# A change to a kernel

A Trainium2 kernel in raw Bass. Each change is traced through the code before it is run; then its result is given, and at the end why.

## The inputs

From the reference program:

~~~python
kernel_name = 'mk_conv_seq_d2_conv_nhwc512_r4_d6e3ec'
~~~

The reference program's inputs, by name, type and shape:

~~~text
x: float32 [8, 32, 32, 128]
L0_conv_ln_scale: float32 [128]
L0_conv_ln_bias: float32 [128]
L0_conv_w_qkv: float32 [128, 384]
L0_conv_b_qkv: float32 [384]
L0_conv_w_out: float32 [128, 128]
L0_conv_b_out: float32 [128]
L1_conv_Win: float32 [128, 128]
L1_conv_b_in: float32 [128]
L1_conv_Wq: float32 [128, 128]
L1_conv_Wk: float32 [128, 128]
L1_conv_Wv: float32 [128, 128]
L1_conv_g1: float32 [128]
L1_conv_be1: float32 [128]
L1_conv_g2: float32 [128]
L1_conv_be2: float32 [128]
L1_conv_Wf1: float32 [128, 256]
L1_conv_bf1: float32 [256]
L1_conv_Wf2: float32 [256, 128]
L1_conv_bf2: float32 [128]
L1_conv_Wout: float32 [128, 128]
L1_conv_bout: float32 [128]
~~~

## The kernel

This version passes the check below. Parts that the changes do not touch are left out, as marked.

~~~python
import concourse.bass as bass
from concourse import mybir
from contextlib import ExitStack
P = 128
IMAGES, SIDE, C = 8, 32, 128
T = SIDE * SIDE
TILES = T // P
HALF = 512
HEADS, HD = 8, 16
PAIRS = HEADS // 2
PARTS = 3
MROW = PARTS * HD
STEPS = PAIRS * TILES
POOL = 4
GRID = SIDE // POOL
POS = GRID * GRID
TOPK = 16
FF = 2 * C
SCALE = HD ** -0.5
SAFE_SQUARES = 60 / SCALE * 2 / 1.02
LN0_EPS, LN1_EPS = 1e-6, 1e-3
RSQRT_MAGIC = float(0x5F3759DF)
AT_LN0, AT_XT, AT_TOKX, AT_XN, AT_Q, AT_K, AT_V = 4, (2, 3), (6, 7), (10, 11), (12, 13), (14, 15), (16, 18)
AT_BOUND, AT_FLAG = (20, 21, 22, 23), 26
AT_AT, AT_TOK, AT_T, AT_Q1, AT_PK, AT_SC, AT_RT, AT_RB = 2, 3, 6, 7, 9, 10, 15, 16
AT_SEL, AT_S2, AT_PT, AT_TOK2, AT_TT2, AT_T2, AT_FF, AT_OUT = 18, 19, 22, 23, 24, 26, 27, 30
AT_VA = (15, 18, 26)
BEFORE = 17
AFTER = 38
FIRST_TURNS = BEFORE
TURNS_0 = PAIRS - 1 + BEFORE
TURNS = PAIRS + BEFORE
KQ_TURN = 11
V_TURN = 14
BEFORE_STEPS = 21
AFTER_STEPS = 43
def two_layers(nc, x, ln_scale, ln_bias, w_qkv, b_qkv, w_out, b_out, Win, b_in, Wq, Wk, Wv, g1, be1, g2, be2,
               Wf1, bf1, Wf2, bf2, Wout, bout, out):
    fp32, f32r, bf16, i32 = mybir.dt.float32, mybir.dt.float32r, mybir.dt.bfloat16, mybir.dt.int32
    ALU = mybir.AluOpType
    ACT = mybir.ActivationFunctionType
    AX = mybir.AxisListType
# ... lines 43 to 45 left out
    with ExitStack() as ctx:
        def sb(name, shape, dt=fp32):
            return ctx.enter_context(nc.sbuf_tensor(name, shape, dt))
        def sem(name):
            return ctx.enter_context(nc.semaphore(name))
        wqkv_s, wo_s, win_s = sb("wqkv_s", [P, 3 * C]), sb("wo_s", [P, C]), sb("win_s", [P, C])
        wq1_s, wkv1_s, wf1_s = sb("wq1_s", [P, C]), sb("wkv1_s", [P, 2 * C]), sb("wf1_s", [P, FF])
        wf2_s, wout_s = sb("wf2_s", [P, 2, C]), sb("wout_s", [P, C])
        cols = sb("cols", [P, 12])
# ... lines 55 to 59 left out
        w2o = sb("w2o", [P, 2, C])
        tok_bias, out_bias = sb("tok_bias", [P, C]), sb("out_bias", [P, C])
# ... lines 62 to 69 left out
        peak, above, flag = sb("peak", [HEADS, 8]), sb("above", [P, 1]), sb("flag", [1, 1], i32)
# ... lines 71 to 92 left out
        tok2, tok2T = sb("tok2", [P, TILES, C]), sb("tok2T", [P, T])
        hT, Y = sb("hT", [P, 2, T]), sb("Y", [P, TILES, C])
        S = ctx.enter_context(nc.psum_tensor("S", [P, 2, T], fp32))
        O = ctx.enter_context(nc.psum_tensor("O", [P, HALF], fp32))
        A = ctx.enter_context(nc.psum_tensor("A", [P, HALF], fp32))
        BC = [ctx.enter_context(nc.psum_tensor(f"BC{i}", [P, HALF], fp32)) for i in range(2)]
# ... lines 99 to 103 left out
        a_filled, a_drained = sem("a_filled"), sem("a_drained")
        b_filled = [sem("b_filled"), sem("c_filled")]
        b_drained = [sem("b_drained"), sem("c_drained")]
        ln0_ready, xn_ready, that_ready = sem("ln0_ready"), sem("xn_ready"), sem("that_ready")
        before_done = sem("before_done")
        att_done = sem("att_done")
        after_done = sem("after_done")
        squares_ready = sem("squares_ready")
        tokx_moved = sem("tokx_moved")
        va_ready = sem("va_ready")
        stack_in = [sem(f"stack_in{j}") for j in range(PAIRS)]
        mrow_in = sem("mrow_in")
        max_filled, max_drained, mneg_ready, max_turned = sem("max_filled"), sem("max_drained"), sem("mneg_ready"), sem("max_turned")
        scores_ready, probs_ready, pv_done, o_copied = sem("scores_ready"), sem("probs_ready"), sem("pv_done"), sem("o_copied")
        e2_exp, e2_ready = sem("e2_exp"), sem("e2_ready")
        pooled_ready, hot_ready = sem("pooled_ready"), sem("hot_ready")
        out_done = sem("out_done")
        sp_passed, pool_passed, pe_passed, dve_passed = sem("sp_passed"), sem("pool_passed"), sem("pe_passed"), sem("dve_passed")
        STACK_DMAS = 2 * (2 * PARTS + 1)
        MAX_TILES = HEADS * TILES
        WEIGHT_DMAS = 8 + 12 + 3
        def next_turn(turns):
            turns[1] += 1
            return turns[0] + turns[1]
        def half(t, h):
            return t[:, h * HALF:(h + 1) * HALF]
        def tiles4(t, h):
            return t[:, 4 * h:4 * h + 4, :]
        def flat4(t, h):
            return tiles4(t, h).rearrange("p a c -> p (a c)")
        block = ctx.enter_context(nc.Block())
        @block.sync
        def _(sp):
            def load_x(n):
                if not (isinstance(n, int) and n == 0):
                    sp.wait_ge(xn_ready, n)
                    sp.wait_ge(before_done, n * BEFORE_STEPS)
                src = x_v[n] if isinstance(n, int) else x_v[bass.ds(n, 1)].rearrange("o p t c -> (o p) t c")
                sp.dma_start(X[:, :, :], src).then_inc(x_in, 16)
            def stack(n, j, turns_before):
                sp.wait_ge(a_drained, turns_before)
                if not (isinstance(n, int) and n == 0):
                    sp.wait_ge(scores_ready, 2 * STEPS * (n - 1) + 2 * TILES * (j + 1))
                for a in range(2):
                    r = HD * (2 * j + a)
                    for part, (q, k) in enumerate(((qh, kh), (qh, kl), (ql, kh))):
                        d = 64 * a + HD * part
                        sp.dma_start(Qs[d:d + HD, j, :].bitcast(fp32), q[r:r + HD, :].bitcast(fp32)).then_inc(stack_in[j], 16)
                        sp.dma_start(Ks[d:d + HD, 2 * j + a, :].bitcast(fp32), k[r:r + HD, :].bitcast(fp32)).then_inc(stack_in[j], 16)
                    d = 64 * a + MROW
                    sp.dma_start(Qs[d:d + 1, j, :].bitcast(fp32), no_maximum[:, :]).then_inc(stack_in[j], 16)
            def row_maximum(n):
                sp.wait_ge(mneg_ready, n + 1)
                for h in range(HEADS):
                    r = 64 * (h % 2) + MROW
                    sp.dma_start(Qs[r:r + 1, h // 2, :].rearrange("o (t q) -> o t q", t=TILES).bitcast(fp32),
                                 mneg[h * TILES:(h + 1) * TILES, :].bitcast(fp32)).then_inc(mrow_in, 16)
            def store(n):
                sp.wait_ge(b_drained[1], (n + 1) * (AFTER // 2))
                dst = out_v[n] if isinstance(n, int) else out_v[bass.ds(n, 1)].rearrange("o p t c -> (o p) t c")
                sp.dma_start(dst, Y[:, :, :]).then_inc(out_done, 16)
            for dst, src in ((wqkv_s[:, :], w_qkv), (wo_s[:, :], w_out), (win_s[:, :], Win), (wq1_s[:, :], Wq),
                             (wkv1_s[:, 0:C], Wk), (wkv1_s[:, C:2 * C], Wv), (wf1_s[:, :], Wf1),
                             (wf2_s[:, :, :], Wf2.rearrange("(a p) c -> p a c", a=2))):
                sp.dma_start(dst, src).then_inc(weights_in, 16)
            sp.dma_start(wout_s[:, :], Wout).then_inc(weights_in, 16)
            load_x(0)
            col = lambda v, s: v[s:s + C].rearrange("(p o) -> p o", o=1)
            for dst, (v, s) in zip((LNS, LNB, BQ, BK, G1, BE1, G2, BE2, cols[:, 8:9], cols[:, 9:10], BO),
                                   ((ln_scale, 0), (ln_bias, 0), (b_qkv, 0), (b_qkv, C), (g1, 0), (be1, 0), (g2, 0),
                                    (be2, 0), (bf1, 0), (bf1, C), (b_out, 0))):
                sp.dma_start(dst, col(v, s)).then_inc(weights_in, 16)
            sp.dma_start(BF2, col(bf2, 0)).then_inc(weights_in, 16)
            for i, (v, s) in enumerate(((b_qkv, 2 * C), (b_in, 0))):
                sp.dma_start(rows[:, i, :], v[s:s + C].partition_broadcast(P)).then_inc(weights_in, 16)
            sp.dma_start(rows[:, 2, :], bout.partition_broadcast(P)).then_inc(weights_in, 16)
            sp.wait_ge(consts, 9)
            sp.wait_ge(vsetup, 1)
            for h in range(HEADS):
                r = 64 * (h % 2) + MROW
                sp.dma_start(Ks[r:r + 1, h, :].bitcast(fp32), k_ones[:, :]).then_inc(stack_in[h // 2], 16)
            for j in range(PAIRS):
                stack(0, j, 10)
            def image(n, base, first=False, last=False):
                sp.wait_ge(a_drained, base)
                sp.sem_inc(sp_passed, 1)
                with sp.If(sp.value_load(flag[0:1, 0:1], min_val=0, max_val=HEADS) > 0):
                    row_maximum(n)
                with sp.Else():
                    sp.sem_inc(mrow_in, 16 * HEADS)
                k_turn = base + (0 if first else 1) + KQ_TURN
                if not last:
                    load_x(n + 1)
                    for j in range(PAIRS - 1):
                        stack(n + 1, j, k_turn)
                if not first:
                    store(n - 1)
                if not last:
                    stack(n + 1, PAIRS - 1, k_turn)
            image(0, FIRST_TURNS, first=True)
            with sp.Fori(1, IMAGES - 1) as n:
                image(n, FIRST_TURNS + TURNS_0 + (n - 1) * TURNS)
            image(IMAGES - 1, FIRST_TURNS + TURNS_0 + (IMAGES - 2) * TURNS, last=True)
            store(IMAGES - 1)
            sp.wait_ge(out_done, 16 * IMAGES)
        @block.gpsimd
        def _(pool):
            def wait(signal, value):
                pool.wait_ge(signal, value)
                pool.sem_inc(pool_passed, 1)
            def step(n, ins):
                ins.then_inc(consts, 1)
                pool.wait_ge(consts, n)
            step(1, pool.memset(ident[:, :], 0.0))
            step(2, pool.affine_select(out=ident[:, :], in_=ident[:, :], compare_op=ALU.not_equal, fill=1.0, base=0,
# ... lines 219 to 231 left out
            def normalise(dst, src, ln, ready, need, done):
                wait(ready, need)
                for t in range(TILES):
                    ins = pool.tensor_scalar(dst[:, t, :], src[:, t, :], ln[:, 0, t:t + 1], ln[:, 1, t:t + 1],
                                             ALU.subtract, ALU.mult)
                ins.then_inc(done, 1)
            def place_v(n, j, v_turn):
                wait(a_drained, v_turn)
                if not (isinstance(n, int) and n == 0):
                    wait(pv_done, STEPS * (n - 1) + TILES * (j + 1))
                pool.tensor_copy(Va[:, :, 2 * j:2 * j + 2, 0:HD],
                                 v_new[:, :, 2 * HD * j:2 * HD * (j + 1)].rearrange("p t (h d) -> p t h d", h=2))\
                    .then_inc(va_ready, 1)
            def square(n, k_turn):
                wait(a_drained, k_turn)
                for i, part in enumerate((qh, kh)):
                    ins = pool.tensor_tensor(squares[:, i, :], part[:, :].bitcast(fp32), part[:, :].bitcast(fp32), ALU.mult)
                ins.then_inc(squares_ready, 1)
            normalise(xn, X, ln0, ln0_ready, 1, xn_ready)
            square(0, 10)
            for j in range(PAIRS):
                place_v(0, j, 12)
            def image(n, base, first=False, last=False):
                v_turn = base + (0 if first else 1) + V_TURN
                if not first:
                    if not (isinstance(n, int) and n == 0):
                        place_v(n, PAIRS - 1, base)
                    wait(b_drained[1], (n - 1) * (AFTER // 2) + 2)
                wait(a_drained, base)
                pool.tensor_copy(tokx[:, :, :], tokx_new[:, :, :]).then_inc(tokx_moved, 1)
                if not last:
                    normalise(xn, X, ln0, ln0_ready, n + 2, xn_ready)
                    square(n + 1, v_turn - V_TURN + KQ_TURN)
                    place_v(n + 1, 0, v_turn)
                    place_v(n + 1, 1, v_turn)
                    place_v(n + 1, 2, v_turn)
# ... lines 268 to 272 left out
        def _(pe):
            def b_turn(n, k):
                b, before = k % 2, n * (AFTER // 2) + k // 2
                if not (isinstance(before, int) and before == 0):
                    pe.wait_ge(b_drained[b], before)
                return BC[b], b_filled[b]
            def b_ready(n, k):
                pe.wait_ge(b_drained[k % 2], n * (AFTER // 2) + k // 2 + 1)
            def a_turn(turns):
                k = next_turn(turns)
                if not (isinstance(k, int) and k == 1):
                    pe.wait_ge(a_drained, k - 1)
            def before_tasks(n, turns, s):
                if s in AT_XT:
# ... lines 287 to 289 left out
                    for t in range(4):
                        mm = pe.transpose(A[:, t * P:(t + 1) * P], X[:, 4 * h + t, :], ident[:, :])
                    mm.then_inc(a_filled, 1)
                if s in AT_TOKX:
                    a_turn(turns)
                    by_token(A, a_filled, [(xT, win_s[:, :])], AT_TOKX.index(s))
                if s in AT_XN:
# ... lines 297 to 299 left out
                    for t in range(4):
                        mm = pe.transpose(A[:, t * P:(t + 1) * P], xn[:, 4 * h + t, :], ident[:, :])
                    mm.then_inc(a_filled, 1)
                if s in AT_Q + AT_K:
                    c, h = (0, AT_Q.index(s)) if s in AT_Q else (C, AT_K.index(s))
                    a_turn(turns)
                    pe.matmul(A[:, :], wqkv_s[:, c:c + C], half(xnT, h), start=True, stop=True).then_inc(a_filled, 1)
                if s in AT_V:
                    a_turn(turns)
# ... lines 309 to 319 left out
            def row_maxima(n):
                for j in range(PAIRS):
                    pe.wait_ge(stack_in[j], 32 + 16 * STACK_DMAS * (n + 1))
                if not (isinstance(n, int) and n == 0):
                    pe.wait_ge(probs_ready, 2 * STEPS * n)
                for t in range(TILES):
                    for h in range(HEADS):
                        k = t * HEADS + h
                        if not (isinstance(n, int) and n == 0 and k < 2):
                            pe.wait_ge(max_drained, MAX_TILES * n + k - 1)
                        r = 64 * (h % 2)
                        for c in range(2):
                            mm = pe.matmul(S[:, k % 2, c * HALF:(c + 1) * HALF],
                                           Qs[r:r + MROW, h // 2, t * P:(t + 1) * P],
                                           Ks[r:r + MROW, h, c * HALF:(c + 1) * HALF], start=True, stop=True)
                        mm.then_inc(max_filled, 1)
                pe.wait_ge(max_drained, MAX_TILES * (n + 1))
                pe.sem_inc(pe_passed, 1)
                pe.transpose(S[0:MAX_TILES, 0, 0:P], mx[:, :], ident[:, :]).then_inc(max_turned, 1)
                pe.wait_ge(mneg_ready, n + 1)
                pe.wait_ge(mrow_in, 16 * HEADS * (n + 1))
            def scores(n, s, a):
                j, kb = s // TILES, s % TILES
                before = 2 * STEPS * n + 2 * s + a - 1
                if not (isinstance(before, int) and before <= 0):
                    pe.wait_ge(probs_ready, before)
                if kb == 0 and a == 0:
                    pe.wait_ge(stack_in[j], 32 + 16 * STACK_DMAS * (n + 1))
                for c in range(2):
                    mm = pe.matmul(S[:, a, c * HALF:(c + 1) * HALF], Ks[:, 2 * j + a, kb * P:(kb + 1) * P],
                                   Qs[:, j, c * HALF:(c + 1) * HALF], start=True, stop=True)
                mm.then_inc(scores_ready, 1)
            def weighted(n, s):
# ... lines 353 to 358 left out
                for a in range(2):
                    for c in range(2):
                        r = 32 * (2 * a + c)
                        mm = pe.matmul(O[r:r + 32, :], Va[:, kb, 2 * j + a, :], Pr[:, s % 2, a, c * HALF:(c + 1) * HALF],
                                       start=(kb == 0), stop=(kb == TILES - 1))
                mm.then_inc(pv_done, 1)
            def turn_o(n, j, turns):
                pe.wait_ge(o_copied, PAIRS * n + j + 1)
                a_turn(turns)
                for t in range(4):
                    mm = pe.transpose(A[:, t * P:(t + 1) * P], Ot[:, t * P:(t + 1) * P], ident[:, :])
                mm.then_inc(a_filled, 1)
            def turn4(bank, filled, src, h):
                for t in range(4):
                    mm = pe.transpose(bank[:, t * P:(t + 1) * P], src[:, 4 * h + t, :], ident[:, :])
                mm.then_inc(filled, 1)
            def by_token(bank, filled, pairs, h):
                for t in range(4):
                    c = (4 * h + t) * P
                    for i, (lhs, w) in enumerate(pairs):
                        mm = pe.matmul(bank[:, t * P:(t + 1) * P], lhs[:, c:c + P], w, start=(i == 0),
                                       stop=(i == len(pairs) - 1))
                mm.then_inc(filled, 1)
            def after_tasks(n, s, attn_turn):
                if s == AT_AT:
                    pe.wait_ge(a_drained, attn_turn)
                    for h in range(2):
                        turn4(*b_turn(n, h), attn, h)
# ... lines 387 to 394 left out
                if s == AT_Q1:
                    for h in range(2):
                        b_ready(n, 4 + h)
                        bank, filled = b_turn(n, 6 + h)
                        pe.matmul(bank[:, :], wq1_s[:, :], half(tT, h), start=True, stop=True).then_inc(filled, 1)
                if s == AT_PK:
                    pe.wait_ge(pooled_ready, n + 1)
                    bank, filled = b_turn(n, 8)
                    pe.matmul(bank[:, 0:POS], wkv1_s[:, 0:C], pooled[:, :], start=True, stop=True).then_inc(filled, 1)
                    bank, filled = b_turn(n, 9)
                    pe.matmul(bank[0:POS, 0:2 * C], pooled[:, :], wkv1_s[:, :], start=True, stop=True).then_inc(filled, 1)
                if AT_SC <= s < AT_SC + PAIRS:
                    j = s - AT_SC
# ... lines 408 to 411 left out
                    for h in range(2):
                        bank, filled = b_turn(n, 10 + 2 * j + h)
                        pe.matmul(bank[:, :], bd_all[:, 2 * j:2 * j + 2, :].rearrange("p a b -> p (a b)"), half(q1T, h),
                                  start=True, stop=True).then_inc(filled, 1)
                if s == AT_RT:
                    b_ready(n, 17)
                    bank, filled = b_turn(n, 18)
                    pe.sem_inc(pe_passed, 1)
                    pe.transpose(bank[0:1, 0:P], r1[:, :], ident[:, :]).then_inc(filled, 1)
                if s == AT_RB:
                    b_ready(n, 18)
                    bank, filled = b_turn(n, 19)
                    pe.matmul(bank[0:POS, 0:POS], ones_row[:, :], red[:, :], start=True, stop=True).then_inc(filled, 1)
                if s == AT_SEL:
                    pe.wait_ge(hot_ready, n + 1)
                    bank, filled = b_turn(n, 20)
                    pe.matmul(bank[:, 0:TOPK], pkv[:, 0:C], hot[:, 0, :], start=True, stop=True).then_inc(filled, 1)
                    bank, filled = b_turn(n, 21)
                    pe.matmul(bank[:, 0:C], hot[:, :, :].rearrange("p a b -> p (a b)"), pkv[:, C:2 * C],
                              start=True, stop=True).then_inc(filled, 1)
                if s == AT_S2:
                    b_ready(n, 20)
                    for h in range(2):
                        by_token(*b_turn(n, 22 + h), [(q1T, bd_k[:, :, :].rearrange("p a b -> p (a b)"))], h)
                if s == AT_PT:
                    pe.wait_ge(e2_ready, n + 1)
                    for h in range(2):
                        turn4(*b_turn(n, 24 + h), E2[:, :, :].rearrange("p (t h) k -> p t (h k)", t=TILES), h)
                if s == AT_TOK2:
                    for h in range(2):
                        b_ready(n, 24 + h)
                        by_token(*b_turn(n, 26 + h), [(E2T, bd_v[:, :, :].rearrange("p a b -> p (a b)"))], h)
                if s == AT_TT2:
                    for h in range(2):
                        b_ready(n, 26 + h)
                        turn4(*b_turn(n, 28 + h), tok2, h)
                if s == AT_T2:
                    pe.wait_ge(that_ready, 2 * n + 2)
                    for h in range(2):
                        turn4(*b_turn(n, 30 + h), that, h)
                if s in (AT_FF, AT_FF + 1):
                    f = s - AT_FF
                    for h in range(2):
                        b_ready(n, 30 + h)
                        bank, filled = b_turn(n, 32 + 2 * f + h)
                        pe.matmul(bank[:, :], wf1_s[:, f * C:(f + 1) * C], half(tT, h), start=True, stop=True)\
                            .then_inc(filled, 1)
                if s == AT_OUT:
                    for h in range(2):
                        b_ready(n, 34 + h)
                        by_token(*b_turn(n, 36 + h), [(tok2T, wout_s[:, :]), (hT[:, 0, :], w2o[:, 0, :]),
                                                      (hT[:, 1, :], w2o[:, 1, :])], h)
            pe.wait_ge(weights_in, 16 * (WEIGHT_DMAS + 1))
            pe.wait_ge(consts, 2)
            pe.transpose(A[:, 0:P], wo_s[:, :], ident[:, :])
            pe.transpose(A[:, P:2 * P], wf2_s[:, 0, :], ident[:, :])
            pe.transpose(A[:, 2 * P:3 * P], wf2_s[:, 1, :], ident[:, :]).then_inc(setup_filled, 1)
            pe.wait_ge(vsetup, 5)
            pe.matmul(BC[0][:, 0:C], wT[:, 0, :], win_s[:, :], start=True, stop=True)
            pe.matmul(BC[0][:, C:2 * C], wT[:, 1, :], wout_s[:, :], start=True, stop=True)
            pe.matmul(BC[0][:, 2 * C:3 * C], wT[:, 2, :], wout_s[:, :], start=True, stop=True).then_inc(setup_filled, 1)
            pe.matmul(BC[1][:, 0:C], vecB[:, 0, :], win_s[:, :], start=True, stop=True)
            pe.matmul(BC[1][:, C:2 * C], vecB[:, 1, :], wout_s[:, :], start=True, stop=True).then_inc(setup_filled, 1)
            pe.wait_ge(vsetup, 9)
            turns = [0, 0]
            for s in range(STEPS):
                before_tasks(0, turns, s)
            def image(n, base, first=False, last=False):
                pe.wait_ge(a_drained, base)
                pe.sem_inc(pe_passed, 1)
                with pe.If(pe.value_load(flag[0:1, 0:1], min_val=0, max_val=HEADS) > 0):
                    row_maxima(n)
                with pe.Else():
                    pe.sem_inc(max_filled, MAX_TILES)
                    pe.sem_inc(max_turned, 1)
                turns = [base, 0]
                for s in range(STEPS):
                    scores(n, s, 0)
                    scores(n, s, 1)
                    if s == 1 and not first:
                        turn_o(n - 1, PAIRS - 1, turns)
                    if s > 1 and s % TILES == 1:
                        turn_o(n, s // TILES - 1, turns)
                    if not last:
                        before_tasks(n + 1, turns, s)
                    if not first:
                        after_tasks(n - 1, s, base + 1)
                    if s > 0:
                        weighted(n, s - 1)
                    elif not first:
                        weighted(n - 1, STEPS - 1)
# ... lines 503 to 512 left out
        def _(act):
            def drain_a(turns):
                k = next_turn(turns)
                act.wait_ge(a_filled, k)
            def drain_b(n, k):
                act.wait_ge(b_filled[k % 2], n * (AFTER // 2) + k // 2 + 1)
                return BC[k % 2], b_drained[k % 2]
            def exps(n, s, a):
                act.wait_ge(scores_ready, 2 * STEPS * n + 2 * s + a + 1)
                used = STEPS * n + s - 1
                if a == 0 and not (isinstance(used, int) and used <= 0):
                    act.wait_ge(pv_done, used)
                act.activation(Pr[:, s % 2, a, :], S[:, a, :], ACT.Exp, scale=SCALE).then_inc(probs_ready, 1)
            def before_tasks(n, turns, s):
                if s in AT_XT:
                    drain_a(turns)
                    act.activation(half(xT, AT_XT.index(s)), A[:, :], ACT.Copy).then_inc(a_drained, 1)
                if s in AT_XN:
                    drain_a(turns)
                    act.activation(half(xnT, AT_XN.index(s)), A[:, :], ACT.Identity, bias=LNB, scale=LNS)\
                        .then_inc(a_drained, 1)
                if s in AT_TOKX + AT_Q + AT_K + AT_V + AT_BOUND + (AT_FLAG,):
                    next_turn(turns)
            def after_tasks(n, s):
                if s in (AT_T, AT_T2):
                    g, be, k0 = (G1, BE1, 4) if s == AT_T else (G2, BE2, 30)
                    for h in range(2):
                        bank, drained = drain_b(n, k0 + h)
                        act.activation(half(tT, h), bank[:, :], ACT.Identity, bias=be, scale=g).then_inc(drained, 1)
                if s in (AT_Q1, AT_PT, AT_TT2):
                    dst, k0 = {AT_Q1: (q1T, 6), AT_PT: (E2T, 24), AT_TT2: (tok2T, 28)}[s]
                    for h in range(2):
                        bank, drained = drain_b(n, k0 + h)
                        act.activation(half(dst, h), bank[:, :], ACT.Copy).then_inc(drained, 1)
                if s == AT_S2:
                    for h in range(2):
                        act.wait_ge(b_drained[h], n * (AFTER // 2) + 12)
                    act.activation(E2[:, :, :], E2[:, :, :], ACT.Exp, scale=SCALE).then_inc(e2_exp, 1)
                if s in (AT_FF, AT_FF + 1):
                    f = s - AT_FF
                    for h in range(2):
                        bank, drained = drain_b(n, 32 + 2 * f + h)
                        act.activation(hT[:, f, h * HALF:(h + 1) * HALF], bank[:, :], ACT.Gelu,
                                       bias=cols[:, 8 + f:9 + f]).then_inc(drained, 1)
            act.wait_ge(weights_in, 16 * (WEIGHT_DMAS + 1))
            turns = [0, 0]
            for s in range(STEPS):
                before_tasks(0, turns, s)
            def image(n, base, first=False, last=False):
                turns = [base, 0]
                for s in range(STEPS):
                    exps(n, s, 0)
                    exps(n, s, 1)
                    if (s == 1 and not first) or (s > 1 and s % TILES == 1):
                        next_turn(turns)
                    if not last:
                        before_tasks(n + 1, turns, s)
                    if not first:
                        after_tasks(n - 1, s)
# ... lines 572 to 578 left out
        def _(dve):
            def step(own, ins):
                ins.then_inc(own[0], 1)
                own[2] += 1
                dve.wait_ge(own[0], own[1] + own[2])
            def drain_a(turns):
                dve.wait_ge(a_filled, next_turn(turns))
            def drain_b(n, k):
                dve.wait_ge(b_filled[k % 2], n * (AFTER // 2) + k // 2 + 1)
                return BC[k % 2], b_drained[k % 2]
            def layer_norm(own, src, st, ln, eps, ready):
# ... lines 590 to 611 left out
            def before_tasks(n, turns, own, s):
# ... lines 613 to 617 left out
                if s in AT_TOKX:
# ... lines 619 to 621 left out
                    dve.tensor_tensor(tiles4(tokx_new, AT_TOKX.index(s)), A[:, :].rearrange("p (t c) -> p t c", t=4),
                                      tok_bias[:, :].unsqueeze(1).to_broadcast([P, 4, C]), ALU.add).then_inc(a_drained, 1)
                if s in AT_Q + AT_K:
                    hi, lo, bias, h = (qh, ql, BQ, AT_Q.index(s)) if s in AT_Q else (kh, kl, BK, AT_K.index(s))
# ... lines 626 to 630 left out
                    dve.scalar_tensor_tensor(out=half(lo, h), in0=A[:, :], scalar=bias, in1=half(hi, h).bitcast(fp32),
                                             op0=ALU.add, op1=ALU.subtract).then_inc(a_drained, 1)
                if s in AT_V:
                    if not (isinstance(n, int) and n == 0):
                        dve.wait_ge(va_ready, PAIRS * n)
                    drain_a(turns)
                    dve.tensor_tensor(tiles4(v_new, AT_V.index(s)), A[:, :].rearrange("p (t c) -> p t c", t=4),
                                      rows[:, 0:1, :].to_broadcast([P, 4, C]), ALU.add).then_inc(a_drained, 1)
                if s in AT_BOUND:
                    i = AT_BOUND.index(s)
                    drain_a(turns)
                    dve.tensor_reduce(peak[:, i:i + 1], A[0:HEADS, :], AX.X, ALU.max).then_inc(a_drained, 1)
                if s == AT_BOUND[3]:
                    dve.wait_ge(a_drained, turns[0] + turns[1])
                    step(own, dve.tensor_reduce(peak[:, 4:6], peak[:, 0:4].rearrange("h (i c) -> h i c", i=2), AX.X, ALU.max))
                    step(own, dve.tensor_tensor(peak[:, 6:7], peak[:, 4:5], peak[:, 5:6], ALU.add))
                    step(own, dve.tensor_scalar(above[0:HEADS, :], peak[:, 6:7], SAFE_SQUARES, None, ALU.is_gt))
                if s == AT_FLAG:
                    drain_a(turns)
                    dve.tensor_copy(flag[:, :], A[0:1, 0:1]).then_inc(a_drained, 1)
            def row_maxima(n):
                for t in range(TILES):
                    for h in range(HEADS):
                        k = t * HEADS + h
                        dve.wait_ge(max_filled, MAX_TILES * n + k + 1)
                        dve.tensor_reduce(mx[:, h * TILES + t:h * TILES + t + 1], S[:, k % 2, :], AX.X, ALU.max)\
                            .then_inc(max_drained, 1)
                dve.wait_ge(max_turned, n + 1)
                dve.tensor_scalar(mneg[:, :], S[0:MAX_TILES, 0, 0:P], -1.0, None, ALU.mult).then_inc(mneg_ready, 1)
            def copy_o(n, j):
                dve.wait_ge(pv_done, STEPS * n + TILES * (j + 1))
                dve.tensor_copy(Ot[:, :], O[:, :]).then_inc(o_copied, 1)
            def divide_o(n, j, turns, own):
                drain_a(turns)
                o = A[:, :].rearrange("p (t a c e) -> p t a c e", t=4, a=2, c=2)
                r = rden[:, :].rearrange("p (t a c) -> p t a c", t=4, a=2)
                step(own, dve.reciprocal(rden[:, :].rearrange("p (u o) -> p u o", o=1),
                                        A[:, :].rearrange("p (u e) -> p u e", e=32)[:, :, HD:HD + 1]))
                for c in range(2):
                    ins = dve.tensor_tensor(
                        attn[:, 4 * c:4 * c + 4, 2 * HD * j:2 * HD * (j + 1)].rearrange("p t (a d) -> p t a d", a=2),
                        o[:, :, :, c, 0:HD], r[:, :, :, c:c + 1].to_broadcast([P, 4, 2, HD]), ALU.mult)
                ins.then_inc(a_drained, 1)
            def after_tasks(n, own, s):
                if s == AT_AT:
# ... lines 676 to 678 left out
                if s == AT_TOK:
                    dve.wait_ge(tokx_moved, n + 1)
                    for h in range(2):
                        bank, drained = drain_b(n, 2 + h)
                        dve.tensor_tensor(flat4(tok, h), bank[:, :], flat4(tokx, h), ALU.add).then_inc(drained, 1)
                        dve.wait_ge(drained, n * (AFTER // 2) + 2)
                    layer_norm(own, tok, st1, ln1, LN1_EPS, after_done)
                    own[2] += 1
# ... lines 687 to 691 left out
                if s == AT_T:
                    for h in range(2):
                        dve.wait_ge(b_drained[h], n * (AFTER // 2) + 3)
                    step(own, dve.tensor_reduce(pooled[:, :].rearrange("p (y x) -> p y x", y=GRID),
                                               tT[:, :].rearrange("p (y a x b) -> p y x a b", y=GRID, a=POOL, x=GRID),
                                               AX.XY, ALU.add))
                    dve.tensor_scalar(pooled[:, :], pooled[:, :], 1.0 / POOL ** 2, None, ALU.mult).then_inc(pooled_ready, 1)
                if s == AT_PK:
                    bank, drained = drain_b(n, 8)
                    step(own, dve.tensor_copy(pkT[:, :], bank[:, 0:POS]))
                    dve.tensor_tensor(bd_all[:, :, :], pkT[:, :].unsqueeze(1).to_broadcast([P, HEADS, POS]),
                                      head_mask[:, :].unsqueeze(2).to_broadcast([P, HEADS, POS]), ALU.mult).then_inc(drained, 1)
                    bank, drained = drain_b(n, 9)
                    dve.tensor_copy(pkv[:, :], bank[0:POS, 0:2 * C]).then_inc(drained, 1)
                if AT_SC <= s < AT_SC + PAIRS:
# ... lines 707 to 713 left out
                    if j == PAIRS - 1:
                        step(own, ins)
                        dve.tensor_reduce(r1[:, :], r8[:, :], AX.X, ALU.max).then_inc(b_drained[1], 1)
                if s == AT_RT:
                    bank, drained = drain_b(n, 18)
                    step(own, dve.tensor_copy(rrow[:, :], bank[0:1, 0:P]))
                    dve.tensor_tensor(red[:, :], rrow[:, 0:POS], rrow[:, POS:2 * POS], ALU.max).then_inc(drained, 1)
                if s == AT_RB:
                    bank, drained = drain_b(n, 19)
                    dve.tensor_copy(rB[:, :], bank[0:POS, 0:POS]).then_inc(drained, 1)
                    dve.wait_ge(drained, n * (AFTER // 2) + 10)
                    step(own, dve.tensor_tensor(rsel[:, :], rB[:, :], ident[0:POS, 0:POS], ALU.mult))
                    step(own, dve.tensor_reduce(rcol[:, :], rsel[:, :], AX.X, ALU.add))
# ... lines 727 to 731 left out
                    dve.tensor_scalar(hot[:, :, :], iota_f[:, :].unsqueeze(1).to_broadcast([POS, HEADS, TOPK]),
                                      rank[:, 0:1], None, ALU.is_equal).then_inc(hot_ready, 1)
                if s == AT_SEL:
                    mask = head_mask[:, :].unsqueeze(2)
                    bank, drained = drain_b(n, 20)
                    dve.tensor_tensor(bd_k[:, :, :], bank[:, 0:TOPK].unsqueeze(1).to_broadcast([P, HEADS, TOPK]),
                                      mask.to_broadcast([P, HEADS, TOPK]), ALU.mult).then_inc(drained, 1)
                    bank, drained = drain_b(n, 21)
                    dve.tensor_tensor(bd_v[:, :, :], bank[:, 0:C].rearrange("p (h d) -> p h d", h=HEADS),
                                      mask.to_broadcast([P, HEADS, HD]), ALU.mult).then_inc(drained, 1)
                if s == AT_S2:
                    G = TILES * HEADS // 2
                    for h in range(2):
                        bank, drained = drain_b(n, 22 + h)
                        sc = bank[:, :].rearrange("p (g k) -> p g k", k=TOPK)
                        step(own, dve.tensor_reduce(m2[:, G * h:G * h + G], sc, AX.X, ALU.max))
                        ins = dve.tensor_tensor(E2[:, G * h:G * h + G, :], sc,
                                                m2[:, G * h:G * h + G].unsqueeze(2).to_broadcast([P, G, TOPK]), ALU.subtract)
                        ins.then_inc(drained, 1)
                    dve.wait_ge(e2_exp, n + 1)
                    step(own, dve.tensor_reduce(den2[:, :], E2[:, :, :], AX.X, ALU.add))
                    step(own, dve.reciprocal(m2[:, :], den2[:, :]))
                    dve.tensor_tensor(E2[:, :, :], E2[:, :, :], m2[:, :].unsqueeze(2).to_broadcast([P, 2 * G, TOPK]),
                                      ALU.mult).then_inc(e2_ready, 1)
                if s == AT_TOK2:
                    for h in range(2):
                        bank, drained = drain_b(n, 26 + h)
                        dve.tensor_tensor(flat4(tok2, h), bank[:, :], flat4(tok, h), ALU.add).then_inc(drained, 1)
                        dve.wait_ge(drained, n * (AFTER // 2) + 14)
                    layer_norm(own, tok2, st1, ln1, LN1_EPS, after_done)
                    own[2] += 1
                    dve.wait_ge(own[0], own[1] + own[2])
                    for t in range(TILES):
                        ins = dve.tensor_scalar(that[:, t, :], tok2[:, t, :], ln1[:, 0, t:t + 1], ln1[:, 1, t:t + 1],
                                                ALU.subtract, ALU.mult)
                    ins.then_inc(that_ready, 1)
                if s == AT_OUT:
                    if not (isinstance(n, int) and n == 0):
                        dve.wait_ge(out_done, 16 * n)
                    for h in range(2):
                        bank, drained = drain_b(n, 36 + h)
                        dve.tensor_tensor(tiles4(Y, h), bank[:, :].rearrange("p (t c) -> p t c", t=4),
                                          out_bias[:, :].unsqueeze(1).to_broadcast([P, 4, C]), ALU.add).then_inc(drained, 1)
            dve.memset(ones_row[:, :], 1.0)
            dve.memset(ones_col[:, :], 1.0)
            dve.memset(above[:, :], 0.0)
            dve.memset(no_maximum[:, :], 0.0)
            dve.memset(k_ones[:, :], 1.0).then_inc(vsetup, 1)
            dve.wait_ge(consts, 8)
            dve.tensor_copy(head_mask_b[:, :], head_mask[:, :])
            dve.tensor_copy(iota_f[:, :], iota_i[:, :]).then_inc(vsetup, 1)
            dve.wait_ge(weights_in, 16 * (WEIGHT_DMAS + 1))
            dve.tensor_copy(vecB[:, 0, :], BO.to_broadcast([P, C])).then_inc(vsetup, 1)
            dve.tensor_copy(vecB[:, 1, :], BF2.to_broadcast([P, C])).then_inc(vsetup, 1)
            dve.wait_ge(setup_filled, 1)
            dve.tensor_copy(wT[:, :, :].rearrange("p a c -> p (a c)"), A[:, 0:3 * P]).then_inc(vsetup, 1)
            dve.wait_ge(setup_filled, 2)
            dve.tensor_copy(wow[:, :], BC[0][:, 0:C]).then_inc(vsetup, 1)
            dve.tensor_copy(w2o[:, :, :].rearrange("p a c -> p (a c)"), BC[0][:, C:3 * C]).then_inc(vsetup, 1)
            dve.wait_ge(setup_filled, 3)
            dve.tensor_tensor(tok_bias[:, :], BC[1][:, 0:C], rows[:, 1, :], ALU.add).then_inc(vsetup, 1)
            dve.tensor_tensor(out_bias[:, :], BC[1][:, C:2 * C], rows[:, 2, :], ALU.add).then_inc(vsetup, 1)
            dve.wait_ge(vsetup, 9)
            turns = [0, 0]
            own = [before_done, 0, 0]
            for s in range(STEPS):
                before_tasks(0, turns, own, s)
            def image(n, base, first=False, last=False):
                dve.wait_ge(a_drained, base)
                dve.sem_inc(dve_passed, 1)
                with dve.If(dve.value_load(flag[0:1, 0:1], min_val=0, max_val=HEADS) > 0):
                    row_maxima(n)
                with dve.Else():
                    dve.sem_inc(max_drained, MAX_TILES)
                    dve.sem_inc(mneg_ready, 1)
                turns = [base, 0]
                own_b = [before_done, (n + 1) * BEFORE_STEPS, 0]
                own_a = [after_done, (n - 1) * AFTER_STEPS if not first else 0, 0]
                own_o = [att_done, n * PAIRS - (0 if first else 1), 0]
                for s in range(STEPS):
                    if s == 0 and not first:
                        copy_o(n - 1, PAIRS - 1)
                    if s > 0 and s % TILES == 0:
                        copy_o(n, s // TILES - 1)
                    if s == 1 and not first:
                        divide_o(n - 1, PAIRS - 1, turns, own_o)
                    if s > 1 and s % TILES == 1:
                        divide_o(n, s // TILES - 1, turns, own_o)
                    if not last:
                        before_tasks(n + 1, turns, own_b, s)
                    if not first:
                        after_tasks(n - 1, own_a, s)
                assert last or own_b[2] == BEFORE_STEPS
                assert first or own_a[2] == AFTER_STEPS
# ... lines 826 to 835 left out
_INS = ['x', 'L0_conv_ln_scale', 'L0_conv_ln_bias', 'L0_conv_w_qkv', 'L0_conv_b_qkv', 'L0_conv_w_out', 'L0_conv_b_out',
# ... lines 837 to 839 left out
_OUTS = [((8, 32, 32, 128), 'float32')]
def kernel(**inputs):
# ... lines 842 to 847 left out
    for name in _INS:
        a = _np.ascontiguousarray(inputs[name])
        arrays[f"in_{name}_dram"] = a
        args.append(nc.dram_tensor(f"in_{name}_dram", a.shape, _mybir.dt.from_np(a.dtype), kind="ExternalInput").ap())
    for i, (shape, dtype) in enumerate(_OUTS):
        dt = _mybir.dt.from_np(_np.dtype(dtype))
        args.append(nc.dram_tensor(f"out_{i}_dram", shape, dt, kind="ExternalOutput").ap())
# ... lines 855 to 859 left out
~~~

## The check

Each version is built for the chip and then run in the instruction-level simulator with its race detector on. The run must end, and the outputs must be finite and agree with the reference within bounds. A version can fail by a data race, a semaphore race, a deadlock, NaN or inf, wrong values, a read of memory that it has not written, or a refusal by the build. The simulator fills memory that was never written with NaN and refuses most reads of bytes that still belong to an earlier tile.

## Change 1, to the kernel above

~~~diff
--- before.py
+++ after.py
@@ -23,7 +23,8 @@
 AT_LN0, AT_XT, AT_TOKX, AT_XN, AT_Q, AT_K, AT_V = 4, (2, 3), (6, 7), (10, 11), (12, 13), (14, 15), (16, 18)
 AT_BOUND, AT_FLAG = (20, 21, 22, 23), 26
 AT_AT, AT_TOK, AT_T, AT_Q1, AT_PK, AT_SC, AT_RT, AT_RB = 2, 3, 6, 7, 9, 10, 15, 16
-AT_SEL, AT_S2, AT_PT, AT_TOK2, AT_TT2, AT_T2, AT_FF, AT_OUT = 18, 19, 22, 23, 24, 26, 27, 30
+AT_SEL, AT_S2, AT_PT, AT_TOK2, AT_TT2, AT_T2, AT_FF, AT_GELU, AT_OUT = 18, 19, 22, 23, 24, 26, (27, 28), 29, (30, 31)
+AT_E2 = 20
 AT_VA = (15, 18, 26)
 BEFORE = 17
 AFTER = 38
@@ -115,7 +116,7 @@
         mrow_in = sem("mrow_in")
         max_filled, max_drained, mneg_ready, max_turned = sem("max_filled"), sem("max_drained"), sem("mneg_ready"), sem("max_turned")
         scores_ready, probs_ready, pv_done, o_copied = sem("scores_ready"), sem("probs_ready"), sem("pv_done"), sem("o_copied")
-        e2_exp, e2_ready = sem("e2_exp"), sem("e2_ready")
+        e2_exp, e2_ready, gelu_ready = sem("e2_exp"), sem("e2_ready"), sem("gelu_ready")
         pooled_ready, hot_ready = sem("pooled_ready"), sem("hot_ready")
         out_done = sem("out_done")
         sp_passed, pool_passed, pe_passed, dve_passed = sem("sp_passed"), sem("pool_passed"), sem("pe_passed"), sem("dve_passed")
@@ -134,10 +135,10 @@
         block = ctx.enter_context(nc.Block())
         @block.sync
         def _(sp):
-            def load_x(n):
+            def load_x(n, xt_turns):
                 if not (isinstance(n, int) and n == 0):
                     sp.wait_ge(xn_ready, n)
-                    sp.wait_ge(before_done, n * BEFORE_STEPS)
+                    sp.wait_ge(a_drained, xt_turns)
                 src = x_v[n] if isinstance(n, int) else x_v[bass.ds(n, 1)].rearrange("o p t c -> (o p) t c")
                 sp.dma_start(X[:, :, :], src).then_inc(x_in, 16)
             def stack(n, j, turns_before):
@@ -167,7 +168,7 @@
                              (wf2_s[:, :, :], Wf2.rearrange("(a p) c -> p a c", a=2))):
                 sp.dma_start(dst, src).then_inc(weights_in, 16)
             sp.dma_start(wout_s[:, :], Wout).then_inc(weights_in, 16)
-            load_x(0)
+            load_x(0, 0)
             col = lambda v, s: v[s:s + C].rearrange("(p o) -> p o", o=1)
             for dst, (v, s) in zip((LNS, LNB, BQ, BK, G1, BE1, G2, BE2, cols[:, 8:9], cols[:, 9:10], BO),
                                    ((ln_scale, 0), (ln_bias, 0), (b_qkv, 0), (b_qkv, C), (g1, 0), (be1, 0), (g2, 0),
@@ -182,9 +183,10 @@
             for h in range(HEADS):
                 r = 64 * (h % 2) + MROW
                 sp.dma_start(Ks[r:r + 1, h, :].bitcast(fp32), k_ones[:, :]).then_inc(stack_in[h // 2], 16)
+            load_x(1, 2)
             for j in range(PAIRS):
                 stack(0, j, 10)
-            def image(n, base, first=False, last=False):
+            def image(n, base, first=False, last=False, load=True):
                 sp.wait_ge(a_drained, base)
                 sp.sem_inc(sp_passed, 1)
                 with sp.If(sp.value_load(flag[0:1, 0:1], min_val=0, max_val=HEADS) > 0):
@@ -192,8 +194,9 @@
                 with sp.Else():
                     sp.sem_inc(mrow_in, 16 * HEADS)
                 k_turn = base + (0 if first else 1) + KQ_TURN
+                if load and not last:
+                    load_x(n + 2, base + (0 if first else 1) + 2)
                 if not last:
-                    load_x(n + 1)
                     for j in range(PAIRS - 1):
                         stack(n + 1, j, k_turn)
                 if not first:
@@ -201,8 +204,9 @@
                 if not last:
                     stack(n + 1, PAIRS - 1, k_turn)
             image(0, FIRST_TURNS, first=True)
-            with sp.Fori(1, IMAGES - 1) as n:
+            with sp.Fori(1, IMAGES - 2) as n:
                 image(n, FIRST_TURNS + TURNS_0 + (n - 1) * TURNS)
+            image(IMAGES - 2, FIRST_TURNS + TURNS_0 + (IMAGES - 3) * TURNS, load=False)
             image(IMAGES - 1, FIRST_TURNS + TURNS_0 + (IMAGES - 2) * TURNS, last=True)
             store(IMAGES - 1)
             sp.wait_ge(out_done, 16 * IMAGES)
@@ -449,18 +453,30 @@
                     pe.wait_ge(that_ready, 2 * n + 2)
                     for h in range(2):
                         turn4(*b_turn(n, 30 + h), that, h)
-                if s in (AT_FF, AT_FF + 1):
-                    f = s - AT_FF
+                if s in AT_FF:
+                    f = AT_FF.index(s)
                     for h in range(2):
                         b_ready(n, 30 + h)
                         bank, filled = b_turn(n, 32 + 2 * f + h)
                         pe.matmul(bank[:, :], wf1_s[:, f * C:(f + 1) * C], half(tT, h), start=True, stop=True)\
                             .then_inc(filled, 1)
-                if s == AT_OUT:
-                    for h in range(2):
-                        b_ready(n, 34 + h)
-                        by_token(*b_turn(n, 36 + h), [(tok2T, wout_s[:, :]), (hT[:, 0, :], w2o[:, 0, :]),
-                                                      (hT[:, 1, :], w2o[:, 1, :])], h)
+                if s == AT_GELU:
+                    for h in range(2):
+                        bank, filled = b_turn(n, 36 + h)
+                        for t in range(4):
+                            c = (4 * h + t) * P
+                            pe.matmul(bank[:, t * P:(t + 1) * P], tok2T[:, c:c + P], wout_s[:, :],
+                                      start=(t == 0), stop=False)
+                if s in AT_OUT:
+                    h = AT_OUT.index(s)
+                    if h == 0:
+                        pe.wait_ge(gelu_ready, n + 1)
+                    for t in range(4):
+                        c = (4 * h + t) * P
+                        for f in range(2):
+                            mm = pe.matmul(BC[h][:, t * P:(t + 1) * P], hT[:, f, c:c + P], w2o[:, f, :],
+                                           start=False, stop=(t == 3 and f == 1))
+                    mm.then_inc(b_filled[h], 1)
             pe.wait_ge(weights_in, 16 * (WEIGHT_DMAS + 1))
             pe.wait_ge(consts, 2)
             pe.transpose(A[:, 0:P], wo_s[:, :], ident[:, :])
@@ -548,12 +564,10 @@
                     for h in range(2):
                         act.wait_ge(b_drained[h], n * (AFTER // 2) + 12)
                     act.activation(E2[:, :, :], E2[:, :, :], ACT.Exp, scale=SCALE).then_inc(e2_exp, 1)
-                if s in (AT_FF, AT_FF + 1):
-                    f = s - AT_FF
-                    for h in range(2):
-                        bank, drained = drain_b(n, 32 + 2 * f + h)
-                        act.activation(hT[:, f, h * HALF:(h + 1) * HALF], bank[:, :], ACT.Gelu,
-                                       bias=cols[:, 8 + f:9 + f]).then_inc(drained, 1)
+                if s == AT_GELU:
+                    for h in range(2):
+                        act.wait_ge(b_drained[h], n * (AFTER // 2) + 18)
+                    act.activation(hT[:, :, :], hT[:, :, :], ACT.Gelu).then_inc(gelu_ready, 1)
             act.wait_ge(weights_in, 16 * (WEIGHT_DMAS + 1))
             turns = [0, 0]
             for s in range(STEPS):
@@ -646,6 +660,8 @@
                     step(own, dve.tensor_tensor(peak[:, 6:7], peak[:, 4:5], peak[:, 5:6], ALU.add))
                     step(own, dve.tensor_scalar(above[0:HEADS, :], peak[:, 6:7], SAFE_SQUARES, None, ALU.is_gt))
                 if s == AT_FLAG:
+                    if not (isinstance(n, int) and n == 0):
+                        dve.wait_ge(mrow_in, 16 * HEADS * n)
                     drain_a(turns)
                     dve.tensor_copy(flag[:, :], A[0:1, 0:1]).then_inc(a_drained, 1)
             def row_maxima(n):
@@ -748,6 +764,8 @@
                         ins = dve.tensor_tensor(E2[:, G * h:G * h + G, :], sc,
                                                 m2[:, G * h:G * h + G].unsqueeze(2).to_broadcast([P, G, TOPK]), ALU.subtract)
                         ins.then_inc(drained, 1)
+                if s == AT_E2:
+                    G = TILES * HEADS // 2
                     dve.wait_ge(e2_exp, n + 1)
                     step(own, dve.tensor_reduce(den2[:, :], E2[:, :, :], AX.X, ALU.add))
                     step(own, dve.reciprocal(m2[:, :], den2[:, :]))
@@ -765,13 +783,19 @@
                         ins = dve.tensor_scalar(that[:, t, :], tok2[:, t, :], ln1[:, 0, t:t + 1], ln1[:, 1, t:t + 1],
                                                 ALU.subtract, ALU.mult)
                     ins.then_inc(that_ready, 1)
-                if s == AT_OUT:
-                    if not (isinstance(n, int) and n == 0):
+                if s in AT_FF:
+                    f = AT_FF.index(s)
+                    for h in range(2):
+                        bank, drained = drain_b(n, 32 + 2 * f + h)
+                        dve.tensor_scalar(hT[:, f, h * HALF:(h + 1) * HALF], bank[:, :], cols[:, 8 + f:9 + f], None, ALU.add)\
+                            .then_inc(drained, 1)
+                if s in AT_OUT:
+                    h = AT_OUT.index(s)
+                    if h == 0 and not (isinstance(n, int) and n == 0):
                         dve.wait_ge(out_done, 16 * n)
-                    for h in range(2):
-                        bank, drained = drain_b(n, 36 + h)
-                        dve.tensor_tensor(tiles4(Y, h), bank[:, :].rearrange("p (t c) -> p t c", t=4),
-                                          out_bias[:, :].unsqueeze(1).to_broadcast([P, 4, C]), ALU.add).then_inc(drained, 1)
+                    bank, drained = drain_b(n, 36 + h)
+                    dve.tensor_tensor(tiles4(Y, h), bank[:, :].rearrange("p (t c) -> p t c", t=4),
+                                      out_bias[:, :].unsqueeze(1).to_broadcast([P, 4, C]), ALU.add).then_inc(drained, 1)
             dve.memset(ones_row[:, :], 1.0)
             dve.memset(ones_col[:, :], 1.0)
             dve.memset(above[:, :], 0.0)
~~~

### Trace

1. Hunks in the diff's order.
 - Constants: AT_FF=(27,28), AT_GELU=29, AT_OUT=(30,31), AT_E2=20.
 - New semaphore gelu_ready.
 - SP: load_x takes xt_turns and waits on a_drained instead of before_done. load_x(1, 2) goes before the first stacks, image n loads n+2, and the loop is Fori(1, 6) with image 6 peeled off.
 - PE: the tok2T products move to s=29 with an open group in BC0/BC1, and the hT products move to s=30 and 31.
 - ACT: one in-place Gelu over hT.
 - DVE: an mrow_in wait before the flag, the E2 sum moved to s=20, FF drains that write hT with the bias, and OUT split in two.

2. Load indices. Image 0 loads 2, images 1..5 load 3..7, image 6 has `load=False`, and image 7 is last. With 0 and 1 loaded up front, each of the 8 images is loaded once. Bases: image 6 uses `(IMAGES - 3) * TURNS` = 5·TURNS = (6-1)·TURNS, and image 7 uses 6·TURNS. Both follow the loop's formula.

3. May load_x(n+2) overwrite X while image n+1 is still being read? X is read by the PE transposes, the DVE statistics and Pool's normalise.
 - PE: in image 0, base=17 and XT takes turns 18 and 19; the wait is 17+0+2=19. In a middle image turn_o at s=1 takes base+1, so XT takes base+2 and base+3; the wait is base+1+2. Both drains imply that both transposes ended.
 - Pool: `sp.wait_ge(xn_ready, n)` with n+2; `normalise(xn, X, ln0, ln0_ready, n + 2, xn_ready)` in image n makes that the (n+2)th increment. Its last instruction carries the increment.
 - DVE: Pool waited for ln0_ready, signalled by layer_norm from the statistics. The body of layer_norm is left out; its signal comes from results computed from X.
 For load_x(1, 2), XT of image 0 takes turns 1 and 2 and xn_ready reaches 1. X is free.

4. The old wait on before_done also held back the whole next image. What leaned on it?
 - xn: Pool rewrites it in image n while PE read it in the previous before_tasks. `wait(a_drained, base)` stands in front of normalise, and base covers every earlier A turn.
 - ln0: the next statistics need x_in of load n+2, which needs xn_ready n+2, after Pool's reads.
 - xT, xnT: ACT's drain waits for a_filled of a later PE turn, and matmuls complete in program order.
 - tokx_new and qh/kh: the lines ahead of those writes (619 to 621, 626 to 630) are left out. Stack DMA completion was never part of load_x's wait, so that protection did not come from it.

5. flag. SP reads flag at the start of image n, and x for image n+1 used to be loaded after that read. Now X is there earlier, so DVE could rewrite flag at s=26 before SP reads it. The new `dve.wait_ge(mrow_in, 16 * HEADS * n)` has n equal to image+1, so it wants 128·(image+1). SP raises mrow_in only inside the branch after value_load: 8 DMAs of 16, or 128 at once in Else. So 128·(image+1) implies that SP read the flag. PE's read precedes its s=26 matmul, which the drain waits for. For n=0 no engine has read flag yet. The next image's increments cannot start before the base wait, so no foreign increment meets the wait.

6. FF and Gelu. Turns 32..35: DVE's drain_b waits b_filled[h] for turn 32+2f+h and increments b_drained. After turn 34, b_drained[0]=19n+18 (turns 0,2,..,34 are 18); after turn 35, b_drained[1]=19n+18. ACT waits for both and then runs Gelu on [128, 2, 1024] in SBUF, same pattern in and out. The bias moved into `dve.tensor_scalar(..., cols[:, 8 + f:9 + f], None, ALU.add)`, with one PSUM tensor input and an SBUF pointer scalar, which is legal.
 Is hT free when DVE writes it in the next image? Its last readers are PE's OUT matmuls, and DVE itself waited for b_filled of turns 36 and 37. Gelu came before those through gelu_ready. hT is free.
 tT: ACT no longer drains FF, but its wait for 19n+18 implies that the FF matmuls ended before ACT rewrites tT.

7. The open group. At s=29 `b_turn(n, 36 + h)` waits b_drained[h] >= 19n+18, so the bank has been drained of turn 34 or 35. `start=(t == 0)` clears the bits of the whole 2 KiB bank on all four quadrants (M=128). The Trainium skill (PSUM, Partial Sum Buffer) says a matmul without first_mm overwrites where the bit is clear and adds where it is set. So t=1..3 overwrite their own columns and set bits, and the s=30/31 matmuls with start=False add to all 512 columns. t=0's data stays and its bits stay set, because t=1..3 have no start and write other columns. Does anything else write BC in between? In after_tasks the next b_turn is turn 0 of the next image, which needs b_drained[0] >= 19(n+1). turn_o and before_tasks use A, weighted uses O, scores uses S. The group stays intact; stop has no effect on hardware by that page.
 tok2T is complete: ACT wrote its halves in turns 28 and 29, the 15th drains, below 18.
 Counts: the s=29 matmuls carry no increment and OUT gives one to b_filled[h] per h, so each reaches 19n+19, as drain_b(n, 36+h) wants.

8. PE's OUT dropped b_ready(n, 34+h); hT is covered by `pe.wait_ge(gelu_ready, n + 1)` at h=0, and h=1 follows in program order. DVE's Y write waits out_done at h=0 only, which precedes h=1. The store waits b_drained[1]=19(n+1), the h=1 drain, issued after h=0 on the same strict FIFO.

9. E2 move. S2 leaves e2_exp to be awaited at s=20, G is defined again there, and m2 is untouched between. own_a still makes the same steps, in the same order, so 43 holds. PT at s=22 waits e2_ready. BOUND's steps at s=20 go through own_b. This closes.

10. Is there a cycle? DVE s=28 needs PE s=28; ACT s=29 needs DVE s=28 and PE's scores; PE s=30 needs ACT s=29; DVE s=30 needs PE s=30 and the store of the image before, which SP issued one image earlier. PE's s=29 wait needs only DVE s=28. SP's load_x(n+2) needs Pool's normalise, which needs turn 3 of after_tasks in image n and stacks already issued. load_x(1, 2) needs X of image 0 and constants, not the stacks. The stacks then wait for turn 10, later than it did. No cycle shows.

11. The tails for the last image (503-512, 572-578, 826-835) are left out; the printed task functions take s from range(STEPS), and 30 and 31 lie inside 32.

12. Weighing. Every printed place closes. The riskiest access is the accumulation split over s=29 to 31 in BC, closed by the start at t=0 and `b_turn`'s drained wait; next comes flag, closed by the mrow_in wait. The forecast is a pass, with the unseen tails and waits as the remaining doubt.

Verdict before the run: it passes the check (chance of passing: 86 in 100).

### Result

The version passed the check.

## Why change 1 passed

A near version failed with a data race:

~~~text
RaceCondition: Single-core race (core 0)
WRITE(flag) without proper synchronization with prior op READ(flag) which is SP_sequencer instruction #101, but this WRITE is only synchronized with SP_sequencer instructions through #99.
Prior Instruction I-153 :  SP TensorLoad out=[R[SP_tmp_load_flag_152]] in=[dt.int32@flag_set:[[1, 1], [1, 1]]] 
Current Instruction I-5982 : DVE TensorCopy wait:S[a_filled]>=37 out=[dt.int32@flag_set:[[1, 1], [1, 1]]] in=[dt.float32@A_set:[[512, 1], [1, 1]]]  update:S[a_drained]++1
~~~

From that version to this one:

~~~diff
--- before.py
+++ after.py
@@ -466,5 +466,6 @@
                         for t in range(4):
                             c = (4 * h + t) * P
-                            pe.matmul(bank[:, t * P:(t + 1) * P], tok2T[:, c:c + P], wout_s[:, :], start=True, stop=False)
+                            pe.matmul(bank[:, t * P:(t + 1) * P], tok2T[:, c:c + P], wout_s[:, :],
+                                      start=(t == 0), stop=False)
                 if s in AT_OUT:
                     h = AT_OUT.index(s)
@@ -474,5 +475,6 @@
                         c = (4 * h + t) * P
                         for f in range(2):
-                            mm = pe.matmul(BC[h][:, t * P:(t + 1) * P], hT[:, f, c:c + P], w2o[:, f, :], start=False, stop=(f == 1))
+                            mm = pe.matmul(BC[h][:, t * P:(t + 1) * P], hT[:, f, c:c + P], w2o[:, f, :],
+                                           start=False, stop=(t == 3 and f == 1))
                     mm.then_inc(b_filled[h], 1)
             pe.wait_ge(weights_in, 16 * (WEIGHT_DMAS + 1))
@@ -659,4 +661,6 @@
                     step(own, dve.tensor_scalar(above[0:HEADS, :], peak[:, 6:7], SAFE_SQUARES, None, ALU.is_gt))
                 if s == AT_FLAG:
+                    if not (isinstance(n, int) and n == 0):
+                        dve.wait_ge(mrow_in, 16 * HEADS * n)
                     drain_a(turns)
                     dve.tensor_copy(flag[:, :], A[0:1, 0:1]).then_inc(a_drained, 1)
~~~

The change was most exposed at flag. In the passing kernel, `load_x(n + 1)` stood after SP's `value_load`, so the next image's data could not arrive before that read. That this held DVE back rests on a wait for x_in in the left-out lines, which is likely. Now `load_x(1, 2)` runs before image 0's read, and image n loads n+2, so that order is gone.

The line that restores it is `dve.wait_ge(mrow_in, 16 * HEADS * n)`. SP raises mrow_in only inside the branch after its read, by 8·16 = 128 per image.

The near version lacks it. Its message names SP's TensorLoad of flag (I-153) and DVE's TensorCopy (I-5982), which waits only for `S[a_filled]>=37`. In image 0 the flag turn is 17+3+17 = 37, so the write belongs to n=1. The added wait asks for 128 there. The rule, from the message, is that a write needs an order after every earlier read.

The near version also had `start=True` for every t. By the Trainium skill's page on PSUM, each such start clears the bits of the whole bank, so the products of t=0..2 would be overwritten by the `start=False` matmuls. `start=(t == 0)` avoids this. That fault is not run: the race was reported first.

The trace in hindsight. The forecast was right. Step 5 decided it: it found that X now arrives before SP's flag read, and closed that with 128·(image+1), which the near version's message confirms as the needed order. Step 7 closed the other real risk, the single start per bank, with the right counts (18 drains of bank 0 up to turn 34, 15 up to turn 28).

The printed code contradicts one detail of step 9: at s=20 BOUND makes only a `tensor_reduce` that increments a_drained, and its steps through own_b come at s=23 (`if s == AT_BOUND[3]:`). The conclusion of step 9 stands, since neither uses own_a.

Step 3 rested partly on the unprinted body of layer_norm, step 4 on the lines ahead of the qh/kh and tokx_new writes, and step 11 on the unprinted tails. The pass settles these doubts for the simulator; it settles nothing about the chip.

To carry over. When a load is moved ahead of a control read on the issuing engine, check whether that program order was what kept a later write of the control word behind the read, and look for a semaphore raised after the read. When a matmul group is split over the columns of one PSUM bank on the same quadrants, check that only the first matmul there has start.
